# A change to a kernel

A Trainium2 kernel in raw Bass. Each change is traced through the code before it is run; then its result is given, and at the end why.

## The inputs

From the reference program:

~~~python
kernel_name = 'mk_cond_seq_d1_seqx_r2_fb3a59'
~~~

The reference program's inputs, by name, type and shape:

~~~text
x: float32 [4, 1024, 512]
cond_1024: float32 [4, 512]
mask_BxS_bk1: bool [4, 1024]
L0_cond_qkv_w: float32 [1536, 512]
L0_cond_qkv_b: float32 [1536]
L0_cond_proj_w: float32 [512, 512]
L0_cond_proj_b: float32 [512]
L0_cond_fc1_w: float32 [2048, 512]
L0_cond_fc1_b: float32 [2048]
L0_cond_fc2_w: float32 [512, 2048]
L0_cond_fc2_b: float32 [512]
L0_cond_ada_w: float32 [3072, 512]
L0_cond_ada_b: float32 [3072]
~~~

## The kernel

This version passes the check below. Parts that the changes do not touch are left out, as marked.

~~~python
from contextlib import ExitStack
import concourse.bass as bass
from concourse import mybir
F32 = mybir.dt.float32
F32R = mybir.dt.float32r
U8 = mybir.dt.uint8
ALU = mybir.AluOpType
ACT = mybir.ActivationFunctionType
AX_X = mybir.AxisListType.X
B, S, C = 4, 1024, 512
HEADS, HD, HIDDEN = 16, 32, 2048
EPS = 1e-6
P = 128
KT = C // P
TT = S // P
G = C // P
HG = HEADS // G
JT = HIDDEN // G // P
N = 512
HALVES = S // N
TILES = HG * TT
STACK = 3 * HD
MASK_ROW = STACK
MAX_ROW = STACK + 1
SCALE = HD ** -0.5
NEG = 1.0e9
QKV_W = 3 * KT * P
FC1_W = KT * JT * P
FC2_W = JT * C
NMOD = 4 * KT
Q_PAIR, K_PAIR, V_PAIR = 2, 0, 1
Q_EARLY_AFTER = 30
FC2_CHUNK_AT_TURN = {1: 0, 2: 1}
V_SPLIT_AFTER = 3
NORM1_BESIDE = {0: (0, 1, 2, 3), 1: (), 2: (4,), 3: (5, 6), 4: (7,), 5: (), 6: (), 7: ()}
EVEN1_AFTER = {0: 0, 1: 2, 3: 4, 4: 6}
ODD1_AFTER = {0: 1, 1: 3, 3: 5, 5: 7}
EARLY = HG - 1
EARLY_TILES = EARLY * TT
TURN0_AFTER = 26
TURN1_AT = 2
TURN2_AT = 6
SPREAD_AT = 12
KEY_ORDER = [(0, 0), (0, 1), (0, 2), (1, 0), (1, 1), (0, 3), (1, 2), (1, 3)] + [(kt, h) for kt in range(2, TT) for h in range(HG)]
LAST_STORES = ((0, 4), (4, 6), (6, 7), (7, 8))
def known(index, value):
    return isinstance(index, int) and index == value
def fillers(n, with_mlp):
    if with_mlp:
        values = [("v", half, k) for half in range(HALVES) for k in range(KT)]
        paired = [("fc2", tt, term) for terms in ((0, 1), (2,)) for tt in range(2) for term in terms]
        slots = list(enumerate(values + paired + [("fc2", tt, term) for tt in range(2, TT - 2) for term in range(3)]))
        slots += [(27, ("fc2", TT - 2, 0)), (29, ("fc2", TT - 1, 0))]
        slots += [(TILES + 2 * i + term - 1, ("fc2", TT - 2 + i, term)) for i in range(2) for term in (1, 2)]
    elif n == G - 1:
# ... lines 56 to 58 left out
    else:
        groups = [(what, half) for what in ("q", "k", "v") for half in range(HALVES)]
        pieces = []
        for index, (what, half) in enumerate(groups):
# ... lines 63 to 66 left out
        if n == 0:
            slots = [(KT + t, piece) for t, piece in slots]
            slots += [(row * (TILES - KT) + k, ("row", row, k)) for row in range(2) for k in range(KT)]
        else:
            slots += [(TILES + 2 * (tt - len(groups)), ("proj", tt, 0)) for tt in range(len(groups), TT)]
    at, due = {}, {}
    for t, (what, i, part) in sorted(slots):
        at.setdefault(t, []).append((what, i, part))
        due[(what, i)] = t + 1
    return at, {t: [u for u in due if due[u] == t] for t in due.values()}
def tail_half(n, what, i):
    if n is None:
        return i % 2
    if what == "row":
        return 1 - i
    if n == G - 1:
        return 0 if what == "ada" else 1
    return (i + 1) % 2 if what == "proj" and i < 6 else i % 2
def held_earlier(n, what, i):
    order = []
    for units in (fillers(n, False)[0][t] for t in sorted(fillers(n, False)[0])):
# ... lines 88 to 106 stand in the diff
        units.append(("key", j))
    return units
def weighed_after(j):
    kt, h = KEY_ORDER[j]
    if kt >= 2:
        return {0: (0, 1) if kt == 2 else None, 1: (kt - 1, 0), 3: (kt - 1, 1)}.get(h)
    return (0, 0) if j == HG * 2 - 1 else None
def keys_through(kt):
    return 1 + max(j for j, (k, h) in enumerate(KEY_ORDER) if k == kt)
def block_kernel(nc, x, cond_t, mask, wqkv, wproj, wfc1, wfc2, proj_b, fc2_b, ada_wt, ada_bt, ada_bg, out):
    x1_dram = nc.dram_tensor("x1_dram", (B, S, C), F32, kind="Internal").ap()
    gate_dram = nc.dram_tensor("gate_dram", (B, 2 * C), F32, kind="Internal").ap()
    bias_dram = nc.dram_tensor("bias_dram", (B, C), F32, kind="Internal").ap()
    with ExitStack() as ctx:
        def sb(name, shape, dt=F32):
            return ctx.enter_context(nc.sbuf_tensor(name, shape, dt))
        def sem(name):
            return ctx.enter_context(nc.semaphore(name))
# ... lines 125 to 134 left out
        ident = sb("ident", [P, P])
        head_sel = sb("head_sel", [2 * HG, P], F32R)
        neg_max = sb("neg_max", [P, TILES])
        den = sb("den", [P, TILES])
        inv_den = sb("inv_den", [P, TILES])
# ... lines 140 to 154 left out
        def in_turn(*layouts):
            made = []
            for layout in layouts:
                with ExitStack() as turn:
                    made.append([turn.enter_context(nc.sbuf_tensor(n, s, d)) for n, s, d in layout])
# ... lines 160 to 174 left out
        u_hi, u_lo = (u_hi0, u_hi1, u_hi2, u_hi3), (u_lo0, u_lo1, u_lo2, u_lo3)
# ... lines 176 to 201 left out
        pair = [ctx.enter_context(nc.psum_tensor(f"pair{i}", [P, S], F32)) for i in range(3)]
# ... lines 203 to 269 left out
        exp_done = sem("exp_done")
        stat_primed = sem("stat_primed")
        stat_step = sem("stat_step")
        stat_ready = sem("stat_ready")
        stat_turned = sem("stat_turned")
        stat_t_ready = sem("stat_t_ready")
        rows_loaded = [sem("early_rows_loaded"), sem("late_rows_loaded")]
        den_loaded = sem("den_loaded")
        score_t_full = sem("score_t_full")
        probs_used = sem("probs_used")
        den_spread = sem("den_spread")
        den_bc_ready = sem("den_bc_ready")
        attn_ready = sem("attn_ready")
        proj_full = sem("proj_full")
        proj_added = sem("proj_added")
        raw_loaded = sem("raw_loaded")
        chunk_loaded = [sem(f"fc2_chunk_loaded{c}") for c in range(JT)]
        w_hi_ready = sem("w_hi_ready")
        w_ready = sem("w_ready")
# ... lines 289 to 295 stand in the diff
        block = ctx.enter_context(nc.Block())
        def token_tiles(part):
            return slice(0, TT) if part is None else slice(part * TT // 2, (part + 1) * TT // 2)
        def row_block(dram, b):
            return dram[bass.ds(b, 1)].rearrange("o (t p) c -> p (o t) c", p=P)
        ada_late = mlp_acc[:, :, :].rearrange("p (i k) c -> p i k c", i=2)
        def ada(i):
            return ada_late[:, {3: 0, 4: 1, 5: 0}[i]] if i > 2 else ada_w[:, i]
        def stacks(n):
            return (alt_q, alt_k) if isinstance(n, int) and n < G and n % 2 else (q_st, k_st)
        def tail_place(half):
            return tail[:, half * N:(half + 1) * N]
        def norm_place(which, t):
            if which == 1 and t < TT // 2:
                return (tail, pair[Q_PAIR])[t // 2], (t % 2) * N
            return (pair[K_PAIR], pair[V_PAIR])[t % 2], (t // 2 % 2) * N
        def proj_place(tt, at_boundary):
            if at_boundary:
                return (pair[V_PAIR], pair[K_PAIR], tail, pair[V_PAIR])[tt // 2][:, (tt % 2) * N:(tt % 2 + 1) * N]
            return pair[(Q_PAIR, V_PAIR)[tt // 2 % 2]][:, (tt % 2) * N:(tt % 2 + 1) * N]
        def fc_weights(part, alone):
            return (w2_hi, w2_lo, w2_in) if part and alone else (w_hi, w_lo, w_in)
        def fc1_place(i):
            of = (pair[Q_PAIR], tail)[i % 4 // 2]
            return of[:, (i % 2) * N:(i % 2 + 1) * N]
        highs, lows = (h1_hi, h2_hi), (h1_lo, h2_lo)
        spare_row = k_st[:, 0, 0:C].bitcast(F32)
        def place(units, what, i):
            return pair[units.index((what, i)) % 3]
        late_row = P // 2
        turns = ((max_cols, max_rows, slice(0, 2 * EARLY_TILES)), (max_cols, max_rows, slice(late_row, late_row + 2 * (TILES - EARLY_TILES))),
                 (den_cols, den_rows, slice(0, 2 * TILES)))
# ... lines 328 to 342 left out
        def _(sp):
# ... lines 344 to 355 left out
            def stack_rows(src, st, part, h, loaded):
                sp.dma_start(st[part * HD:(part + 1) * HD, h, :].bitcast(F32),
                             src[h * HD:(h + 1) * HD, :].bitcast(F32)).then_inc(loaded[h], 16)
# ... lines 359 to 393 left out
            def late_rows_and_denominators(n):
                for late, heads in ((0, slice(0, EARLY)), (1, slice(EARLY, HG))):
                    sp.wait_ge(stat_t_ready, 3 * n + late + 1)
                    sp.dma_start(stacks(n)[0][MAX_ROW:MAX_ROW + 2, heads, :].bitcast(F32).rearrange("r h (t j) -> r (h t) j", j=P),
                                 max_rows[turns[late][2], :]).then_inc(rows_loaded[late], 16)
                sp.wait_ge(stat_t_ready, 3 * n + 3)
                sp.dma_start(den_row[:, :].bitcast(F32).rearrange("h (t j) -> h t j", j=P),
                             den_rows[0:2 * TILES, :]).then_inc(den_loaded, 16)
# ... lines 402 to 513 left out
        def _(pool):
            nc.gpsimd.memset(ident[:, :], 0.0).then_inc(ident_zero, 1)
# ... lines 516 to 518 left out
            nc.gpsimd.affine_select(out=ident[:, :], in_=ident[:, :], compare_op=ALU.not_equal, fill=1.0,
# ... lines 520 to 528 left out
            def split_low(part, m, alone=False):
                hi, lo, raw = fc_weights(part, alone)
                for c in range(JT):
                    cols = slice(c * N, (c + 1) * N)
                    pool.wait_ge(w_hi_ready, 2 * JT * m + JT * part + c + 1)
                    rest = range(2, JT) if part and not alone and c == 1 else ()
# ... lines 535 to 562 left out
            def start_sums(b):
                if known(b, 0):
                    pool.wait_ge(stat_ready, 3)
# ... lines 566 to 574 left out
            def finish(b):
                pool.wait_ge(x1_again, 32 * b)
                pool.wait_ge(fc2_added, TT * G * b)
# ... lines 578 to 584 left out
            def step(n, g, m, b, ln1=None, ln2=None, fin=None):
# ... lines 586 to 627 left out
                elif known(g, G - 1):
# ... lines 629 to 636 left out
            split_low(1, m, alone=True)
            with pool.Fori(1, G) as g:
                m = g + (B - 1) * G
                split_low(0, m, alone=True)
                split_low(1, m, alone=True)
        def norm_evacuate(eng_is_act, which, b, t):
            for k in range(KT):
                src, o = norm_place(which, t)
                src = src[:, o + k * P:o + (k + 1) * P]
                dst = x_next[:, t, k * P:(k + 1) * P] if eng_is_act else src
                sh = mod[:, 2 * KT * which + k:2 * KT * which + k + 1]
                sc = mod[:, 2 * KT * which + KT + k:2 * KT * which + KT + k + 1]
                if eng_is_act:
                    done = nc.scalar.activation(dst, src, ACT.Identity, bias=sh, scale=sc)
                else:
                    done = nc.vector.tensor_scalar(dst, src, sc, sh, ALU.mult, ALU.add)
            done.then_inc((odd_out if t % 2 else even_out)[which], 1)
        @block.scalar
        def _(act):
            act.wait_ge(small_loaded, 64)
            nc.scalar.activation(silu[:, :], cond[:, :], ACT.Exp, scale=-1.0).then_inc(silu_exp, 1)
            def standard_deviation(which, b, part=None):
                ts = token_tiles(part)
                act.wait_ge(var_ready[which], b + 1 if part is None else 2 * b + part + 1)
                nc.scalar.activation(std[:, ts], mean_var[:, ts, 1], ACT.Sqrt, bias=eps_col[:, 0:1]).then_inc(std_ready[which], 1)
            def v_out(n, half, place):
                act.wait_ge(v_full, HALVES * n + half + 1)
                nc.scalar.activation(v_ch[:, half * N:(half + 1) * N], tail_place(place), ACT.Identity,
                                     bias=qkv_in[:, QKV_W + 2:QKV_W + 3]).then_inc(v_ch_ready, 1)
            def normalize2(b, m):
                act.wait_ge(w_ready, 2 * JT * m + JT)
                nc.scalar.activation(table_warm[:, :], eps_col[:, 0:1], ACT.Sqrt)
                for part in range(2):
                    standard_deviation(1, b, part)
                    act.wait_ge(norm2_shift, 2 * b + part + 1)
                    for t in range(TT)[token_tiles(part)]:
                        nc.scalar.activation(x_next[:, t, :], attn_acc[:, t, :], ACT.Identity, bias=shift[:, t:t + 1],
# ... lines 674 to 676 left out
            def even_high(which, b, tiles):
                for t in tiles:
                    evacuate(which, b, t)
                    act.wait_ge(even_out[which], TT // 2 * b + t // 2 + 1)
                    nc.scalar.activation(highs[which][:, :, t * P:(t + 1) * P],
                                         x_next[:, t, :].rearrange("p (k c) -> p k c", c=P), ACT.Copy).then_inc(even_split[which], 1)
            def gelus(m, alone=False, more=False, n=None, ln1=None, mask_b=None):
                for i in range(JT * HALVES):
                    j, half = i % JT, i // JT
                    act.wait_ge(fc1_full, JT * HALVES * m + i + 1)
                    if i == 1 and not alone:
                        for h in range(HG):
                            act.wait_ge(q_loaded[h], 16 * 3 * (n + 1))
                    if i == 2 and not alone:
                        act.wait_ge(k_lo_ready, n + 1)
                    if i == 3 and not alone:
                        for h in range(HG):
# ... lines 694 to 701 stand in the diff
                    if more and i == V_SPLIT_AFTER:
                        v_weights_high(n + 1)
                    c = i - (1 if alone else JT + 1)
                    if 0 <= c < (JT if alone else 2 if mask_b is None else 0):
                        fc2_high(m, c, alone)
                    if mask_b is not None and i == 0:
                        mask_rows_of_head(mask_b, 0)
            def v_weights_high(n):
                act.wait_ge(wqkv_loaded, 16 * (n + 1))
                nc.scalar.activation(qkv_hi[:, 2 * N:3 * N], qkv_in[:, 2 * N:3 * N], ACT.Copy).then_inc(v_w_hi_ready, 1)
            def fc1_high(m):
                act.wait_ge(raw_loaded, 16 * (m + 1))
                for c in range(JT):
                    cols = slice(c * N, (c + 1) * N)
                    nc.scalar.activation(w_hi[:, cols], w_in[:, cols], ACT.Copy).then_inc(w_hi_ready, 1)
            def mask_rows_of_head(b, h):
                act.wait_ge(mask_loaded, 16 * (b + 1))
                row = mask_u8[MASK_ROW:MASK_ROW + 1, :]
                nc.scalar.activation(k_st[MASK_ROW:MASK_ROW + 1, h, :], row, ACT.Copy, scale=NEG, bias=-NEG)
                nc.scalar.activation(q_st[MASK_ROW:MASK_ROW + 1, h, :], row, ACT.Copy).then_inc(mask_rows, 2)
            def fc2_high(m, c, alone=False):
                hi, _, raw = fc_weights(1, alone)
# ... lines 724 to 731 left out
            def set_mask_rows(b):
# ... lines 733 to 735 left out
                nc.scalar.activation(k_st[MASK_ROW:MASK_ROW + 1, :, :], row, ACT.Copy, scale=NEG, bias=-NEG).then_inc(mask_rows, 1)
# ... lines 737 to 742 left out
            def lone_start(n, ln1):
# ... lines 744 to 752 left out
                nc.scalar.activation(v_tok[:, :, :].rearrange("p t c -> p (t c)"), pair[V_PAIR][:, :], ACT.Copy).then_inc(v_ready, 1)
# ... lines 754 to 757 left out
                nc.scalar.activation(q_hi[:, :], qf[:, :], ACT.Copy).then_inc(q_hi_ready, 1)
            def k_high(n):
                act.wait_ge(k_full_ready, HALVES * (n + 1))
                nc.scalar.activation(k_hi[:, :], kf[:, :], ACT.Copy).then_inc(k_hi_ready, 1)
            def step(n, g, m, b, ln1=None, ln2=None, fin=None):
                if m is None:
                    lone_start(n, ln1)
                else:
                    q_high(n)
                    if ln2 is not None:
                        normalize2(ln2, m)
                    k_high(n)
                    if ln1 is not None:
                        standard_deviation(0, ln1)
                    if ln2 is not None:
                        even_high(1, ln2, (4, 6))
                    act.wait_ge(attn_ready, HALVES * n)
                    act.wait_ge(v_t, n + 1)
# ... lines 776 to 782 stand in the diff
                            v_out(n + 1, half, tail_half(None if m is not None else n, what, half))
                for t in range(TILES):
                    if ln2 is not None and t in FC2_CHUNK_AT_TURN:
                        fc2_high(m, FC2_CHUNK_AT_TURN[t])
                    moved_out(t)
                    dst = place(units, "score", t)
                    act.wait_ge(neg_max_ready, TILES * n + t + 1)
                    nc.scalar.activation(dst[:, :], dst[:, :], ACT.Exp, bias=neg_max[:, t:t + 1],
                                         accum_out=den[:, t:t + 1]).then_inc(exp_done, 1)
                moved_out(TILES)
                if m is not None:
                    act.wait_ge(u_lo_used, m + 1)
                if m is None and n < G - 1:
                    for h in range(HG):
                        act.wait_ge(q_loaded[h], 16 * 3 * (n + 2))
                        act.wait_ge(k_loaded[h], 16 * 3 * (n + 2))
                for j, (kt, h) in enumerate(KEY_ORDER):
                    act.wait_ge(score_t_full, TILES * n + j + 1)
                    if j == JT and m is not None:
                        act.wait_ge(fc2_full, TT * (m + 1))
                    if kt >= 2 and h == 0:
                        act.wait_ge(probs_used, HALVES * (TT * n + kt - 1))
                    nc.scalar.activation(probs[:, (kt % 2) * HG + h, :], place(units, "key", j)[:, :], ACT.Exp).then_inc(exp_done, 1)
# ... lines 806 to 811 left out
            gelus((B - 1) * G, alone=True)
            with act.Fori(1, G) as g:
                m = g + (B - 1) * G
                fc1_high(m)
                gelus(m, alone=True)
        @block.vector
        def _(dve):
# ... lines 819 to 838 left out
            def gate_row(row):
                nc.vector.tensor_tensor(gate_rows[:, row * C:(row + 1) * C], tail_place(1 - row)[0:B, :],
# ... lines 841 to 902 left out
            def odd_high(which, b, tiles):
                def full(t):
                    src, o = norm_place(which, t)
                    return src[:, o:o + N].rearrange("p (k c) -> p k c", c=P)
# ... lines 907 to 918 left out
                dve.wait_ge(mod_ready[1], 2 * b + 2)
                odd_high(1, b, tiles)
            def qk_weights_high(n):
                dve.wait_ge(wqkv_loaded, 16 * n + 16)
                nc.vector.tensor_scalar(qkv_in[:, 0:N], qkv_in[:, 0:N], SCALE, None, ALU.mult)
                nc.vector.tensor_scalar(qkv_in[:, QKV_W:QKV_W + 1], qkv_in[:, QKV_W:QKV_W + 1], SCALE, None, ALU.mult).then_inc(wq_scaled, 1)
                nc.vector.tensor_copy(qkv_hi[:, N:2 * N], qkv_in[:, N:2 * N])
                dve.wait_ge(wq_scaled, n + 1)
                nc.vector.tensor_copy(qkv_hi[:, 0:N], qkv_in[:, 0:N]).then_inc(qk_w_hi_ready, 1)
            def v_weights_high(n):
                nc.vector.tensor_copy(qkv_hi[:, 2 * N:3 * N], qkv_in[:, 2 * N:3 * N]).then_inc(v_w_hi_ready, 1)
            variance1(0)
            normalize1(0)
            qk_weights_high(0)
            v_weights_high(0)
            dve.wait_ge(ada_done, 2)
            modulation(0)
            pick_mod(0, 0)
# ... lines 937 to 949 stand in the diff
                for i in range(JT * HALVES if alone else JT * HALVES - 1):
                    j, half = i % JT, i // JT
                    cols = slice(half * N, (half + 1) * N)
                    dve.wait_ge(u_hi_ready, JT * HALVES * m + i + 1)
                    nc.vector.tensor_tensor(u_lo[j][:, cols], fc1_place(i), u_hi[j][:, cols].bitcast(F32),
                                            ALU.subtract).then_inc(u_ready, 1)
                    if ln1 is not None and i in ODD1_AFTER:
                        odd_high(0, ln1, (ODD1_AFTER[i],))
            def add_projection(tiles, n, b, at_boundary=False, beside_scores=False):
                dve.wait_ge(acc_ready, b + 1)
                for tt in tiles:
                    dve.wait_ge(proj_full, TT * n + tt + 1)
                    full = tail_place(tail_half(n + 1, "proj", tt)) if beside_scores else proj_place(tt, at_boundary)
                    nc.vector.tensor_tensor(attn_acc[:, tt, :], full,
                                            attn_acc[:, tt, :], ALU.add).then_inc(proj_added, 1)
            def fc2_add(m, tt, half, alone=False):
                dve.wait_ge(fc2_full, TT * m + tt + 1)
                nc.vector.tensor_tensor(mlp_acc[:, tt, :], (pair[K_PAIR] if alone else tail)[:, half * N:(half + 1) * N], mlp_acc[:, tt, :],
                                        ALU.add).then_inc(fc2_added, 1)
            def mask_half(n, i, half, src):
                dst, ready = ((qf, q_full_ready), (kf, k_full_ready))[i]
                cols = slice(half * N, (half + 1) * N)
                dve.wait_ge(qkv_full, 2 * HALVES * n + HALVES * i + half + 1)
                nc.vector.scalar_tensor_tensor(out=dst[:, cols], in0=src,
                                               scalar=qkv_in[:, QKV_W + i:QKV_W + i + 1], in1=mask_u8[:, cols],
                                               op0=ALU.add, op1=ALU.mult).then_inc(ready, 1)
            def mask_q_or_k(n, i):
                for half in range(HALVES):
                    mask_half(n, i, half, pair[(Q_PAIR, K_PAIR)[i]][:, half * N:(half + 1) * N])
            def step(n, g, m, b, ln1=None, ln2=None, fin=None):
                if known(n, 0):
# ... lines 981 to 983 left out
                    nc.vector.tensor_copy(v_tok[:, :, :].rearrange("p t c -> p (t c)"), pair[V_PAIR][:, :]).then_inc(v_ready, 1)
                elif m is None and ln1 is not None:
# ... lines 986 to 989 left out
                if m is not None:
# ... lines 991 to 999 left out
                        scale_and_shift2(ln2, 1)
                    mask_half(n, 1, 0, pair[K_PAIR][:, 0:N])
                    if ln2 is None:
                        mask_half(n, 1, 1, pair[K_PAIR][:, N:2 * N])
                    dve.wait_ge(v_t, n + 1)
                    nc.vector.tensor_copy(v_tok[:, :, :].rearrange("p t c -> p (t c)"), pair[V_PAIR][:, :]).then_inc(v_ready, 1)
                    if not known(g, 0):
                        add_projection(range(TT), n - 1, b)
                    if ln1 is not None:
                        normalize1(ln1)
                    if ln2 is not None:
                        mask_half(n, 1, 1, pair[K_PAIR][:, N:2 * N])
                        odd_h2(ln2, (5, 7))
                    if ln1 is not None:
                        dve.wait_ge(mod_ready[0], ln1 + 1)
                if m is not None:
                    u_low(m, False, ln1)
# ... lines 1017 to 1023 stand in the diff
                    dve.wait_ge(neg_max_ready, TILES * n + end)
                    nc.vector.tensor_copy(max_cols[:, high].bitcast(F32R), neg_max[:, first:end]).then_inc(stat_step, 1)
                    dve.wait_ge(stat_step, 4 * n + i + 1)
                    nc.vector.tensor_tensor(max_cols[:, low], neg_max[:, first:end], max_cols[:, high], ALU.subtract).then_inc(stat_ready, 1)
                def turned_out(i):
                    _, rows, which = turns[i]
                    if i == 0:
                        dve.wait_ge(consts_ready, 2)
                        if not known(n, 0):
                            dve.wait_ge(den_loaded, 16 * n)
                    if i == 2:
# ... lines 1035 to 1041 stand in the diff
                            fc2_add(m, i, i % 2)
                        elif what == "proj":
                            add_projection((i,), n - 1, b, beside_scores=True)
                        elif what == "row":
                            dve.wait_ge(ada_done, 3 + i)
                            gate_row(i)
                            if i == 1:
                                gated_bias_row()
                        elif what in ("q", "k"):
                            mask_half(n + 1, 0 if what == "q" else 1, i, tail_place(tail_half(n, what, i)))
                        elif what == "ada" and i == 4:
                            dve.wait_ge(ada_done, 6)
                            modulation(1)
                for t in range(TILES):
                    if known(n, 0) and t == 2:
# ... lines 1057 to 1064 stand in the diff
                    nc.vector.tensor_reduce(neg_max[:, t:t + 1], place(units, "score", t)[:, :], AX_X, ALU.max,
                                            negate=True).then_inc(neg_max_ready, 1)
                    if t == EARLY_TILES - 1:
                        max_split(0, 0, EARLY_TILES)
                    if t == TURN0_AFTER + 1:
                        turned_out(0)
                max_split(1, EARLY_TILES, TILES)
                turned_out(1)
                for t in range(TILES, TILES + 3):
                    filled(t)
                dve.wait_ge(exp_done, 2 * TILES * n + TILES)
                nc.vector.reciprocal(inv_den[:, :], den[:, :]).then_inc(stat_step, 1)
                dve.wait_ge(stat_step, 4 * n + 3)
                nc.vector.tensor_copy(den_cols[:, 0:TILES].bitcast(F32R), inv_den[:, :]).then_inc(stat_step, 1)
                dve.wait_ge(stat_step, 4 * n + 4)
                nc.vector.tensor_tensor(den_cols[:, TILES:2 * TILES], inv_den[:, :], den_cols[:, 0:TILES],
                                        ALU.subtract).then_inc(stat_ready, 1)
                for t in (TILES + 3, TILES + 4):
# ... lines 1083 to 1085 left out
                nc.vector.tensor_copy(den_bc[:, :], place(units, "spread", 0)[:, :]).then_inc(den_bc_ready, 1)
# ... lines 1087 to 1089 left out
                elif m is not None and more:
# ... lines 1091 to 1110 left out
            with dve.Fori(0, G - 1) as g:
                m = g + (B - 1) * G
                u_low(m, alone=True)
                for tt in range(TT):
                    fc2_add(m, tt, tt % 2, True)
            u_low(B * G - 1, alone=True)
            dve.wait_ge(x1_again, 32 * (B - 1) + 16)
            for tt in range(TT):
                fc2_add(B * G - 1, tt, tt % 2, True)
                dve.wait_ge(fc2_added, TT * (B * G - 1) + tt + 1)
# ... lines 1121 to 1124 left out
        def _(pe):
# ... lines 1126 to 1136 left out
            def modulate_row(i, k, half):
                if k == 0:
                    pe.wait_ge(ada_loaded[i], 16)
                last = nc.tensor.matmul(tail_place(half)[0:B, :], sl[:, k, :], ada(i)[:, k, :], start=k == 0, stop=k == KT - 1)
                if k == KT - 1:
                    last.then_inc(ada_done, 1)
            def transpose_tile(which, b, t):
                src = x_next
                dst, o = norm_place(which, t)
# ... lines 1146 to 1149 left out
                for k in range(KT):
                    last = nc.tensor.transpose(dst[:, o + k * P:o + (k + 1) * P], src[:, t, k * P:(k + 1) * P], ident[:, :])
                last.then_inc(norm_t[which], 1)
            def fc1(m, i, h2_lo_at=None):
# ... lines 1154 to 1156 left out
                dst = fc1_place(i)
                if i < JT:
                    pe.wait_ge(w_ready, 2 * JT * m + j + 1)
                for a, (w, h) in enumerate(((w_lo, h2_hi), (w_hi, h2_hi), (w_hi, h2_lo))):
# ... lines 1161 to 1163 left out
                    for k in range(KT):
                        last = nc.tensor.matmul(dst, w[:, (j * KT + k) * P:(j * KT + k + 1) * P], h[:, k, half * N:(half + 1) * N],
                                                start=a == 0 and k == 0, stop=a == 2 and k == KT - 1)
                last.then_inc(fc1_full, 1)
            def fc2_piece(m, tt, term):
                if term == 0:
                    if tt >= 2:
                        pe.wait_ge(fc2_added, TT * m + tt - 1)
# ... lines 1172 to 1178 left out
                fc2_term(tt, term, *((u_lo, w_hi), (u_hi, w_hi), (u_hi, w_lo))[term], tt % 2)
            def three_terms(dst, i, half, k):
                cols = slice((i * KT + k) * P, (i * KT + k + 1) * P)
                w_low = qkv_lo[:, cols]
                for a, (w, h) in enumerate(((w_low, h1_hi), (qkv_hi[:, cols], h1_hi), (qkv_hi[:, cols], h1_lo))):
                    last = nc.tensor.matmul(dst, w, h[:, k, half * N:(half + 1) * N],
                                            start=k == 0 and a == 0, stop=k == KT - 1 and a == 2)
                return last
            def v_piece(n, half, k, place):
                if k == 0:
                    pe.wait_ge(v_w_ready, n + 1)
                last = three_terms(tail_place(place), 2, half, k)
                if k == KT - 1:
                    last.then_inc(v_full, 1)
            def query_or_key_piece(i, half, k, dst):
                last = three_terms(dst, i, half, k)
                if k == KT - 1:
                    last.then_inc(qkv_full, 1)
            def fc2_term(tt, term, u, w, half, alone=False):
                for j in range(JT):
                    last = nc.tensor.matmul((pair[K_PAIR] if alone else tail)[:, half * N:(half + 1) * N], u[j][:, tt * P:(tt + 1) * P],
# ... lines 1200 to 1202 left out
                elif term == 0 and tt == TT - 1 and not alone:
                    last.then_inc(u_lo_used, 1)
            def fc2_alone(m):
                pe.wait_ge(fc2_added, TT * m)
                pe.wait_ge(w_ready, 2 * JT * (m + 1))
                pe.wait_ge(u_ready, JT * HALVES * m + JT)
                for tt in range(TT):
                    if tt >= 2:
                        pe.wait_ge(fc2_added, TT * m + tt - 1)
                    if tt == TT // 2:
                        pe.wait_ge(u_ready, JT * HALVES * (m + 1))
                    fc2_term(tt, 0, u_hi, w2_hi, tt % 2, True)
                    fc2_term(tt, 1, u_hi, w2_lo, tt % 2, True)
                    fc2_term(tt, 2, u_lo, w2_hi, tt % 2, True)
            def project(n, tiles, at_boundary=False, beside_scores=False):
                for tt in tiles:
                    pe.wait_ge(attn_ready, HALVES * n + tt // (TT // HALVES) + 1)
                    full = tail_place(tail_half(n + 1, "proj", tt)) if beside_scores else proj_place(tt, at_boundary)
                    nc.tensor.matmul(full, attn_ch[:, tt * P:(tt + 1) * P],
                                     w_proj[:, :], start=True, stop=True).then_inc(proj_full, 1)
            def query_or_key(place, half):
                for k in range(KT):
                    query_or_key_piece((Q_PAIR, K_PAIR).index(place), half, k, pair[place][:, half * N:(half + 1) * N])
# ... lines 1226 to 1240 left out
            def step(n, g, m, b, ln1=None, ln2=None, fin=None):
                if known(n, 0):
                    query_or_key(Q_PAIR, 0)
                    pe.wait_ge(even_low[0], TT // 2)
                    pe.wait_ge(odd_low[0], TT // 2)
                if m is not None or known(n, 0):
                    query_or_key(Q_PAIR, 1)
# ... lines 1248 to 1250 left out
                if m is not None or known(n, 0):
                    query_or_key(K_PAIR, 0)
                    if ln2 is None:
                        query_or_key(K_PAIR, 1)
# ... lines 1255 to 1261 left out
                for t in range(TT):
                    last = nc.tensor.transpose(pair[V_PAIR][:, t * P:(t + 1) * P], v_ch[:, t * P:(t + 1) * P], ident[:, :])
# ... lines 1264 to 1273 left out
                if ln2 is not None:
# ... lines 1275 to 1277 left out
                    query_or_key(K_PAIR, 1)
# ... lines 1279 to 1300 left out
                elif ln1 is not None:
                    pe.wait_ge(v_ready, n + 1)
                    for t in range(TT):
                        transpose_tile(0, ln1, t)
                for which, ln in ((0, ln1), (1, ln2)):
                    if ln is not None:
                        pe.wait_ge(even_out[which], TT // 2 * ln + TT // 2)
                pe.wait_ge(mask_rows, 2 * (b + 1))
                if ln2 is not None:
                    pe.wait_ge(mask_spread, 32 * b)
                pe.wait_ge(q_full_ready, HALVES * (n + 1))
                pe.wait_ge(k_full_ready, HALVES * (n + 1))
                if m is not None:
                    pe.wait_ge(v_ready, n + 1)
                more = not (known(b, B - 1) and known(g, G - 1))
                at = fillers(n, m is not None)[0]
                if m is not None and not known(g, 0):
                    pe.wait_ge(proj_added, TT * n)
# ... lines 1319 to 1325 stand in the diff
                            if m is not None:
                                pe.wait_ge(fc2_added, TT * (m + 1))
                            elif n > 0:
# ... lines 1329 to 1334 stand in the diff
                                                probs[:, (kt % 2) * HG + h, half * N:(half + 1) * N],
                                                start=kt == 0, stop=kt == TT - 1)
                    last.then_inc(probs_used, 1)
                def free_half(what, i):
                    earlier, j = held_earlier(n, what, i) or (None, None)
                    if earlier is None and n > 0:
                        pe.wait_ge(attn_ready, HALVES * n)
                    elif earlier is None:
                        pe.wait_ge(v_ch_ready, i + 1)
                    if earlier == "row":
                        pe.wait_ge(gates_ready, j + 1)
                    if earlier == "proj":
                        pe.wait_ge(proj_added, TT * (n - 1) + j + 1)
                    elif earlier in ("q", "k"):
                        pe.wait_ge((q_full_ready, k_full_ready)[earlier == "k"], HALVES * (n + 1) + j + 1)
                    elif earlier == "v":
                        pe.wait_ge(v_ch_ready, HALVES * (n + 1) + j + 1)
                def fill(t):
                    for what, i, part in at.get(t, ()):
                        half = tail_half(None if m is not None else n, what, i)
# ... lines 1355 to 1360 stand in the diff
                        elif what == "proj":
                            if i == 0:
                                pe.wait_ge(wproj_gated, n)
                            project(n - 1, (i,), beside_scores=True)
                        elif what == "row":
                            modulate_row((2, 5)[i], part, half)
                        elif what in ("q", "k"):
                            if what == "q" and i == 0 and part == 0:
                                pe.wait_ge(qk_w_ready, n + 2)
                            query_or_key_piece(0 if what == "q" else 1, i, part, tail_place(half))
                        elif what == "ada":
                            modulate_column(i, part)
                        elif more:
                            if m is not None and part == 0:
                                pe.wait_ge(u_ready, JT * HALVES * (m + 1) - 1 + i)
                            if ln1 is not None and part == 0:
# ... lines 1377 to 1382 stand in the diff
                        if before == "score":
                            pe.wait_ge(exp_done, 2 * TILES * n + prev + 1)
                        elif before == "key":
                            pe.wait_ge(exp_done, 2 * TILES * n + TILES + prev + 1)
                        elif before == "turn":
                            pe.wait_ge(stat_t_ready, 3 * n + prev + 1)
                        else:
                            pe.wait_ge(den_bc_ready, n + 1)
                    if p == Q_PAIR and m is not None:
                        pe.wait_ge(u_ready, JT * HALVES * m + JT + 2)
                    if p == V_PAIR:
                        for which, ln in ((0, ln1), (1, ln2)):
                            if ln is not None:
                                pe.wait_ge(odd_low[which], TT // 2 * ln + TT // 2)
                    if p == V_PAIR and m is None:
                        pe.wait_ge(v_ready, n + 1)
                    dst = pair[p % 3]
                    if what == "score":
                        h, qt = i // TT, i % TT
                        if qt == 0:
                            pe.wait_ge(q_loaded[h], 16 * 3 * (n + 1))
                            pe.wait_ge(k_loaded[h], 16 * 3 * (n + 1))
                        for half in range(HALVES):
                            last = nc.tensor.matmul(dst[:, half * N:(half + 1) * N], stacks(n)[0][0:MAX_ROW, h, qt * P:(qt + 1) * P],
# ... lines 1407 to 1415 stand in the diff
                            pe.wait_ge(rows_loaded[0], 16 * (n + 1))
                        if kt == 0 and h == EARLY:
                            pe.wait_ge(rows_loaded[1], 16 * (n + 1))
                        for half in range(HALVES):
                            last = nc.tensor.matmul(dst[:, half * N:(half + 1) * N], stacks(n)[1][0:MAX_ROW + 2, h, kt * P:(kt + 1) * P],
# ... lines 1421 to 1426 stand in the diff
                        pe.wait_ge(den_loaded, 16 * (n + 1))
                        for half in range(HALVES):
                            last = nc.tensor.matmul(dst[:, half * N:(half + 1) * N], head_sel[:, :], den_row[:, half * N:(half + 1) * N],
                                                    start=True, stop=True)
                        last.then_inc(den_spread, 1)
                if more and (m is not None or n == G - 1):
                    pe.wait_ge(qk_w_ready, n + 2)
                    pe.wait_ge(exp_done, 2 * TILES * n + TILES + Q_EARLY_AFTER)
                    query_or_key(Q_PAIR, 0)
                for half in range(HALVES):
                    weigh(TT - 1, half)
            loops(pe, step)
            last_projection(B * G - 1)
            m = (B - 1) * G
            pe.wait_ge(proj_added, TT * G * B - 2)
            for t in range(TT // 2):
                transpose_tile(1, B - 1, t)
            for split in (even_split, odd_split):
                pe.wait_ge(split[1], TT // 2 * (B - 1) + TT // 4)
            for i in range(JT * HALVES):
                if i == JT:
                    pe.wait_ge(even_low[1], TT // 2 * B)
                    pe.wait_ge(odd_low[1], TT // 2 * B)
                fc1(m, i, h2_lo_at=TT // 2 * (B - 1) + TT // 4 if i == 0 else None)
                if i < 2:
                    pe.wait_ge(proj_added, TT * G * B)
                    for t in range(2 * i + 4, 2 * i + 6):
                        transpose_tile(1, B - 1, t)
            fc2_alone(m)
# ... lines 1456 to 1460 left out
def kernel(x, cond_1024, mask_BxS_bk1, L0_cond_qkv_w, L0_cond_qkv_b, L0_cond_proj_w, L0_cond_proj_b,
# ... lines 1462 to 1465 left out
    def rows(a):
# ... lines 1467 to 1476 left out
    arrays = {
        "x": rows(x),
        "cond_t": rows(np.asarray(cond_1024).reshape(B, KT, P).transpose(2, 1, 0).reshape(P, KT * B)),
        "mask": rows(mask_BxS_bk1),
        "wqkv": rows(wrapped(np.concatenate([qkv, qkv_b], axis=2))),
        "wproj": rows(np.asarray(L0_cond_proj_w).T.reshape(G, P, C)),
        "wfc1": rows(wrapped(np.concatenate([fc1, fc1_b], axis=2))),
        "wfc2": rows(fc2),
        "proj_b": rows(np.asarray(L0_cond_proj_b).reshape(1, 1, C)),
        "fc2_b": rows(np.asarray(L0_cond_fc2_b).reshape(1, 1, C)),
        "ada_wt": rows(ada),
        "ada_bt": rows(ada_b[[0, 1, 3, 4]].transpose(2, 0, 1).reshape(P, NMOD)),
        "ada_bg": rows(ada_b[[2, 5]].reshape(1, 2 * C)),
# ... lines 1490 to 1496 left out
~~~

## The check

Each version is built for the chip and then run in the instruction-level simulator with its race detector on. The run must end, and the outputs must be finite and agree with the reference within bounds. A version can fail by a data race, a semaphore race, a deadlock, NaN or inf, wrong values, a read of memory that it has not written, or a refusal by the build. The simulator fills memory that was never written with NaN and refuses most reads of bytes that still belong to an earlier tile. The race detector takes semaphore waits and drains, with what follows from them, as order. Queue order serves between TensorE's matmuls and transposes, except in the row-tile case below; on another engine it does not order a compute instruction's write after an earlier compute instruction's read, whatever the distance. It also counts as data races, when nothing orders them, two engines on one PSUM bank and 32-partition quadrant, reads included; two matmuls from different row tiles of one tiling mode into one bank and quadrant; and two Pool instructions in which different Q7 cores both read or both write the same 16 partitions, the cores being counted from each operand's start partition. A wait on an engine's compute instruction covers its earlier compute instructions. Most reads of SBUF or PSUM bytes last written under another tensor's name are refused, padding included.

## Change 1, to the kernel above

~~~diff
--- before.py
+++ after.py
@@ -88,19 +88,19 @@
         order += [(w, j) for w, j, part in units if part == 0]
     same = [u for u in order[:order.index((what, i))] if tail_half(n, *u) == tail_half(n, what, i)]
     return same[-1] if same else None
-def query_units():
+def query_units(with_mlp):
     units = []
     for t in range(TILES):
         units.append(("score", t))
-        if t == TURN0_AFTER:
+        if t == TURN0_AFTER and not with_mlp:
             units.append(("turn", 0))
     return units
-def key_units():
+def key_units(with_mlp):
     units = []
     for j in range(TILES):
         if j == TURN1_AT:
             units.append(("turn", 1))
-        if j == TURN2_AT:
+        if j == TURN2_AT and not with_mlp:
             units.append(("turn", 2))
         if j == SPREAD_AT:
             units.append(("spread", 0))
@@ -289,7 +289,6 @@
         fc1_full = sem("fc1_full")
         u_hi_ready = sem("u_hi_ready")
         u_ready = sem("u_ready")
-        u_last_hi = sem("u_last_hi")
         fc2_full = sem("fc2_full")
         u_lo_used = sem("u_lo_used")
         fc2_added = sem("fc2_added")
@@ -694,8 +693,7 @@
                             act.wait_ge(k_loaded[h], 16 * 3 * (n + 1))
                     src = fc1_place(i)
                     bias = w_in[:, FC1_W + j:FC1_W + j + 1]
-                    if alone or i < JT * HALVES - 1:
-                        nc.scalar.activation(u_hi[j][:, half * N:(half + 1) * N], src, ACT.Gelu_apprx_tanh, bias=bias)
+                    nc.scalar.activation(u_hi[j][:, half * N:(half + 1) * N], src, ACT.Gelu_apprx_tanh, bias=bias)
                     nc.scalar.activation(src, src, ACT.Gelu_apprx_tanh, bias=bias).then_inc(u_hi_ready, 1)
                     if ln1 is not None and i in EVEN1_AFTER:
                         even_high(0, ln1, (EVEN1_AFTER[i],))
@@ -776,7 +774,7 @@
                     gelus(m, False, not (known(b, B - 1) and known(g, G - 1)), n, ln1, b if ln2 is not None else None)
                 more = not (known(b, B - 1) and known(g, G - 1))
                 due = fillers(n, m is not None)[1]
-                units = query_units() + key_units()
+                units = query_units(m is not None) + key_units(m is not None)
                 def moved_out(t):
                     for what, half in due.get(t, ()):
                         if what == "v" and more:
@@ -937,13 +935,9 @@
             dve.wait_ge(mod_ready[0], 1)
             odd_high(0, 0, (1, 3))
             odd_high(0, 0, (5, 7))
-            def u_last_high(m):
+            def u_last_low(m):
                 i = JT * HALVES - 1
                 dve.wait_ge(u_hi_ready, JT * HALVES * (m + 1))
-                nc.vector.tensor_copy(u_hi[JT - 1][:, N:2 * N], fc1_place(i)).then_inc(u_last_hi, 1)
-            def u_last_low(m):
-                i = JT * HALVES - 1
-                dve.wait_ge(u_last_hi, m + 1)
                 nc.vector.tensor_tensor(u_lo[JT - 1][:, N:2 * N], fc1_place(i), u_hi[JT - 1][:, N:2 * N].bitcast(F32),
                                         ALU.subtract).then_inc(u_ready, 1)
             def u_low(m, alone=False, ln1=None):
@@ -1017,7 +1011,7 @@
                     dve.wait_ge(mlp_acc_loaded, 16 * b)
                 more = not (known(b, B - 1) and known(g, G - 1))
                 due = fillers(n, m is not None)[1]
-                units = query_units() + key_units()
+                units = query_units(m is not None) + key_units(m is not None)
                 def max_split(i, first, end):
                     base = turns[i][2].start
                     high, low = slice(base, base + end - first), slice(base + end - first, base + 2 * (end - first))
@@ -1035,7 +1029,8 @@
                         dve.wait_ge(rows_loaded[0], 16 * (n + 1))
                         dve.wait_ge(rows_loaded[1], 16 * (n + 1))
                     dve.wait_ge(stat_turned, 3 * n + i + 1)
-                    nc.vector.tensor_copy(rows[which, :], place(units, "turn", i)[which, 0:P]).then_inc(stat_t_ready, 1)
+                    src = tail_place(1) if m is not None and i != 1 else place(units, "turn", i)
+                    nc.vector.tensor_copy(rows[which, :], src[which, 0:P]).then_inc(stat_t_ready, 1)
                 def filled(t):
                     for what, i in due.get(t, ()):
                         if what == "fc2":
@@ -1057,8 +1052,6 @@
                         qk_weights_high(1)
                         v_weights_high(1)
                     if m is not None and t == 1:
-                        u_last_high(m)
-                    if m is not None and t == 2:
                         u_last_low(m)
                     filled(t)
                     dve.wait_ge(score_full, TILES * n + t + 1)
@@ -1319,7 +1312,7 @@
                 if m is None:
                     if n % 2:
                         pe.wait_ge(alt_primed, 32)
-                units = query_units() + key_units()
+                units = query_units(m is not None) + key_units(m is not None)
                 def weigh(kt, half):
                     if half == 0:
                         if kt == 0:
@@ -1329,6 +1322,8 @@
                                 pe.wait_ge(proj_added, TT * n)
                             pe.wait_ge(v_ch_ready, HALVES * (n + 2) if more else HALVES * (n + 1))
                         pe.wait_ge(exp_done, 2 * TILES * n + TILES + keys_through(kt))
+                    elif kt == 0 and m is not None:
+                        pe.wait_ge(stat_t_ready, 3 * n + 3)
                     for h in range(HG):
                         last = nc.tensor.matmul(tail[h * HD:(h + 1) * HD, half * N:(half + 1) * N],
                                                 v_tok[:, kt, h * HD:(h + 1) * HD],
@@ -1355,6 +1350,8 @@
                         if m is None and part == 0:
                             free_half(what, i)
                         if what == "fc2":
+                            if i == TT - 1 and part == 0:
+                                pe.wait_ge(stat_t_ready, 3 * n + 1)
                             if i < 2 and part == 0 and more:
                                 pe.wait_ge(v_ch_ready, HALVES * (n + 1) + i + 1)
                             fc2_piece(m, i, part)
@@ -1377,6 +1374,9 @@
                                 pe.wait_ge(even_low[0], TT // 2 * ln1 + TT // 4 * (i + 1))
                                 pe.wait_ge(odd_low[0], TT // 2 * ln1 + TT // 4 * (i + 1))
                             v_piece(n + 1, i, part, half)
+                def turn(i, dst):
+                    pe.wait_ge(stat_ready, 3 * n + i + 1)
+                    nc.tensor.transpose(dst[:, 0:P], turns[i][0][:, :], ident[:, :]).then_inc(stat_turned, 1)
                 for p, (what, i) in enumerate(units):
                     if p >= 3:
                         before, prev = units[p - 3]
@@ -1407,9 +1407,11 @@
                                                     stacks(n)[1][0:MAX_ROW, h, half * N:(half + 1) * N], start=True, stop=True)
                         last.then_inc(score_full, 1)
                         fill(i)
+                        if m is not None and i == TURN0_AFTER:
+                            pe.wait_ge(fc2_added, TT * m + TT - 2)
+                            turn(0, tail_place(1))
                     elif what == "turn":
-                        pe.wait_ge(stat_ready, 3 * n + i + 1)
-                        nc.tensor.transpose(dst[:, 0:P], turns[i][0][:, :], ident[:, :]).then_inc(stat_turned, 1)
+                        turn(i, dst)
                     elif what == "key":
                         kt, h = KEY_ORDER[i]
                         if i == 0:
@@ -1421,6 +1423,9 @@
                                                     stacks(n)[0][0:MAX_ROW + 2, h, half * N:(half + 1) * N], start=True, stop=True)
                         last.then_inc(score_t_full, 1)
                         fill(TILES + i)
+                        if m is not None and i == TURN2_AT - 1:
+                            pe.wait_ge(fc2_added, TT * (m + 1))
+                            turn(2, tail_place(1))
                         if weighed_after(i) is not None:
                             weigh(*weighed_after(i))
                     else:
~~~

### Trace

1. Hunks, in the diff's order.
- `query_units` and `key_units` take `with_mlp`, which drops `("turn", 0)` and `("turn", 2)` from the unit list that rotates over `pair[0..2]`.
- Semaphore `u_last_hi` is removed.
- In `gelus`, ACT now writes `u_hi[j]` for i = 7 in the non-alone case too.
- ACT builds `units` with the flag.
- On DVE, `u_last_high` goes and `u_last_low` waits on `u_hi_ready`.
- DVE builds `units` with the flag; `turned_out` reads `tail_place(1)` for turns 0 and 2 when an MLP runs.
- `u_last_low` moves from t = 2 to t = 1.
- PE builds `units` with the flag; `weigh(0, 1)` waits on `stat_t_ready`; fc2 tile 7 term 0 waits on `stat_t_ready`; a `turn` helper appears; turns 0 and 2 are issued after score 26 and key 5 into `tail_place(1)`.

2. u_hi hand-over. Is the last quarter of `u_hi[3]` complete when DVE subtracts it? ACT writes it, then issues the in-place activation that carries `.then_inc(u_hi_ready, 1)`. DVE waits for `JT * HALVES * (m + 1)`, which is 8(m+1), and a wait on an ACT instruction covers the earlier one. The `.bitcast(F32)` read is unchanged. fc2's reads of the previous `u_hi[3]` are covered by ACT's own `act.wait_ge(fc2_full, TT * (m + 1))` at j = 4 in the previous MLP step.

3. Does the earlier `u_last_low` disturb tail half 1? fc1 output 7 sits there (7 % 4 // 2 = 1, 7 % 2 = 1). The v pieces of half 1 start at slot 4 and wait for `u_ready` at 8(m+1) - 1 + 1 = 8(m+1), which is this subtraction. DVE gets there after the reduce of score 0, so no cycle arises.

4. Turn 0 in tail half 1. The filler slots are v at 0–7, fc2 tiles 0 and 1 at 8–13, and tiles 2 to 5 at 14–25. Tile 6 term 0 is at 27 and tile 7 term 0 at 29. After score 26, PE waits for `fc2_added` 8m+6, so tile 5 (half 1) has been read. DVE adds tile 5 in `filled(26)`, before reduce 26, so that wait can be met. `stat_ready` 3n+1 comes from `max_split(0, ...)` after t = 23. DVE reads the turn after t = 27, and tile 7 waits for `stat_t_ready` 3n+1 at slot 29. Tile 6 uses half 0, another bank. This move is ordered.

5. Turn 2 in tail half 1. After key 5, PE waits for `fc2_added` 8(m+1). Tile 7's last term is at slot TILES+3, due at TILES+4, and DVE's tuple `(TILES + 3, TILES + 4)` covers it; its body is left out. The next writer of half 1 is `weigh(0, 1)`, which now waits for `stat_t_ready` 3n+3. `weigh(0, 0)` writes half 0 only. The `stat_turned` order stays 0, 1, 2, since turn 1 comes after key 1.

6. Removing two units shifts every later unit's slot. Which constants depended on the old positions? TILES = 4 * 8 = 32. The old list has 32 scores, 32 keys, 3 turns and 1 spread, 68 units in all. Its last three are key 29 at p = 65, key 30 at 66 and key 31 at 67, thus `pair[2]`, `pair[0]`, `pair[1]`. The new MLP list has 66 units: scores at 0–31, keys 0 and 1 at 32 and 33, turn 1 at 34, keys 2–11 at 35–44, spread at 45, and keys 12–31 at 46–65. So key 29 is at 63 (`pair[0]`), key 30 at 64 (`pair[1]`) and key 31 at 65 (`pair[2]`). ACT finds the same place through `place(units, "key", j)`.

7. Who uses `pair[2]` next? After the unit loop PE runs, for `more and (m is not None or n == G - 1)`:
`pe.wait_ge(exp_done, 2 * TILES * n + TILES + Q_EARLY_AFTER)` then `query_or_key(Q_PAIR, 0)`.
`Q_PAIR` is 2 and `Q_EARLY_AFTER` is still 30. The wait is met when key 29 has been through Exp. In the old list key 29 was the last tenant of `pair[2]`, so 30 was exactly right. Now key 31 is the last tenant, and its Exp needs the count 64n + 64 while PE waits only for 64n + 62.

8. Does another wait cover key 31's Exp? Entering p = 65 waits for unit 62, key 28. `weigh(6, 0)` after j = 29 waits for `keys_through(6)` = 28 exps. `weigh(6, 1)` after j = 31 has no exp wait. `qk_w_ready` n+2 concerns the weight split; its producers are partly left out, and no printed line ties it to key 31. The wait for all 32 exps is in `weigh(TT - 1, 0)`, after the query matmuls. Nothing closes this.

9. Consequence. The matmul writes `pair[2][:, 0:N]` while ACT reads `pair[2][:, :]` for key 31. This is two engines on one PSUM bank and the same quadrants, unordered. The Trainium skill's PSUM page says such access is neither arbitrated nor stalled. If the matmul wins, half of the last key's scores is also overwritten.

10. The non-MLP list keeps 68 units, so the n = G - 1 boundary step keeps its old match. In the next step the K and V banks are written after `weigh(7, 0)` has waited for all 32 exps, so they stay ordered.

11. Forecast: the tail-half moves and the u_hi change hold on the printed lines. The early query in MLP steps is under-waited by two exps, and the first such step should raise a data race on `pair[2]`. Wrong values would only follow from the same overlap.

Verdict before the run: it fails with a data race (chance of passing: 4 in 100).

### Result

The version failed with a data race.

~~~text
PsumBankConflict: PSUM bank conflict (core 0): Activation READ(pair2) and the earlier PE WRITE(pair2) both use PSUM bank 4, partitions 0-31, and nothing orders them: the earlier instruction is PE instruction #1795 and engine Activation is only synchronized with PE instructions through #1789.
Prior Instruction I-10590 :  PE Matmult out=[dt.float32@pair2_set:[[1024, 128], [1, 512]]] in=[dt.float32r@h1_hi_set:[[4096, 128], [1, 512]], dt.float32r@qkv_hi_set:[[1536, 128], [1, 128]]] start_tensor_calc=False stop_tensor_calc=False tile_size=(128, 128) tile_position=(0, 0) 
Current Instruction I-2615 : ACT Activation wait:S[score_t_full]>=160 out=[dt.float32@probs_set+7168:[[8192, 128], [1, 1024]]] in=[dt.float32@pair2_set:[[1024, 128], [1, 1024]], 0, 1, 0] func=ActivationFunctionType.Exp  update:S[exp_done]++1
~~~

## Trying a fix

Steps 6 to 9 found this. ACT's `score_t_full>=160` is 32 * 4 + 32: key 31 of n = 4, read from `pair2`. PE's earlier write #1795, bank 4, uses `h1_hi` and `qkv_hi`: the early query. MLP steps need all `TILES` key exps; the boundary step keeps 30.

~~~diff
--- before.py
+++ after.py
@@ -1437,5 +1437,5 @@
                 if more and (m is not None or n == G - 1):
                     pe.wait_ge(qk_w_ready, n + 2)
-                    pe.wait_ge(exp_done, 2 * TILES * n + TILES + Q_EARLY_AFTER)
+                    pe.wait_ge(exp_done, 2 * TILES * n + TILES + (Q_EARLY_AFTER if m is None else TILES))
                     query_or_key(Q_PAIR, 0)
                 for half in range(HALVES):
~~~

With m set, PE now waits for 64n + 64, so key 31's Exp has left `pair[2]` before the query writes it. `weigh(TT - 1, 0)` needs that same count next, and key 31's Exp needs only `weigh(5, 1)` from PE, so no cycle arises. The boundary step is unchanged. The remaining risk is a fault in a later MLP step or in left-out lines tied to the old rotation; the printed lines show none. Chance of passing: 88 in 100.

The patched version passed the check.

The run confirms the simulated order; the patched version was not run on a chip. The patch cures the fault: 64n + 64 is key 31's own count. The forecast says that Exp "needs only `weigh(5, 1)` from PE"; it also needs `score_t_full`, already issued. The query half no longer overlaps the Exps of keys 30 and 31. A rotation shifted for the MLP list alone, so that key 29 is again the last tenant of `pair[2]`, could be another place to mend, with the waits at `p == Q_PAIR` and `p == V_PAIR` moved along (not run). Setting `Q_PAIR` to 0 for both lists would not do with the wait for 30 exps kept: in the 68-unit list the last tenant of `pair[0]` is key 30, which a wait for 30 exps does not cover.

## Why change 1 failed

The check requires any two engines on one PSUM bank and 32-partition quadrant to be ordered, and the Trainium skill's PSUM page supports it. Before the change, key 29 was the last tenant of `pair[2]`, so `Q_EARLY_AFTER` covered that pair's last reader.

A chip can be harmed too: by that page colliding reads return wrong data, and the matmul can overwrite scores not yet read (not run).

The trace in hindsight. The forecast of a data race on `pair[2]` was right. Steps 6 and 7 decided it, and both recount. One phrase in step 2 is wrong: `u_hi[JT - 1][:, N:2 * N]` is the second half of `u_hi[3]`, whose columns run to S = 2 * N, and not its last quarter. The hand-over argued there is unaffected.

Step 8 left `qk_w_ready` open because its producers are partly left out; the message settles it with "nothing orders them". Step 5 rested on the left-out body under `(TILES + 3, TILES + 4)`. The patched version keeps the tail-half turns and the `u_last_low` change of steps 2 to 5, so the simulator run found no fault there. Step 10's claim for the 68-unit list also recounts: the patched wait leaves that list its 30.

To carry over. When units are removed from, added to or moved within a list whose position modulo 3 chooses the PSUM pair, recompute the last tenant of each pair and check every fixed pair constant and wait count after the loop against it, separately for each variant of the list.
